# A change to a kernel

A Trainium2 kernel in raw Bass. Each change is traced through the code before it is run; then its result is given, and at the end why.

## The inputs

The reference program's inputs, by name, type and shape:

~~~text
x: float32 [32, 64, 256]
ctx_1024: float32 [32, 64, 128]
fside_BxSx2_0: float32 [32, 64, 2]
L0_xattn_Wq: float32 [256, 256]
L0_xattn_Wkv: float32 [128, 512]
L0_xattn_Wout: float32 [256, 256]
L0_xattn_bout: float32 [256]
L0_ffn_gamma: float32 [256]
L0_ffn_beta: float32 [256]
L0_ffn_mu: float32 [256, 16, 128]
L0_ffn_scale: float32 [1]
L0_ffn_W1: float32 [16, 256, 64]
L0_ffn_b1: float32 [16, 64]
L0_ffn_W2: float32 [16, 64, 256]
L0_ffn_b2: float32 [16, 256]
~~~

## The kernel

This version passes the check below. Parts that the changes do not touch are left out, as marked.

~~~python
import concourse.bass as bass
from concourse import mybir
from contextlib import ExitStack
F32 = mybir.dt.float32
F32R = mybir.dt.float32r
ALU = mybir.AluOpType
ACT = mybir.ActivationFunctionType
AX = mybir.AxisListType
P = 128
BATCH, SEQ, DIM, CDIM = 32, 64, 256, 128
TILES = BATCH * SEQ // P
KD = DIM // P
HEADS, HD = 32, 8
EXPERTS, SLOTS, HID = 16, 128, 64
ES = EXPERTS * SLOTS
AHEAD = 4
BANK = 512
LN_EPS = 1e-5
L2_EPS = 1e-12
ROPE_FREQ = (1.0, 0.01)
SAFE = 80.0
GROUPS = 4
HC = HID + 1
def wait(eng, sem, value):
    if isinstance(value, int) and value <= 0:
        return
    eng.wait_ge(sem, value)
def build(nc, x, ctx_in, pos, Wq, Wkv, Wout, bout, gamma, beta, mu, scale, W1, b1, W2, b2, out):
    ctx = ExitStack()
    with ctx:
        def sb(name, *shape, dt=F32):
            return ctx.enter_context(nc.sbuf_tensor(name, list(shape), dt))
        def split(name, *shape):
            return sb(name + "_h", *shape, dt=F32R), sb(name + "_l", *shape, dt=F32R)
        def sem(name):
            return ctx.enter_context(nc.semaphore(name))
        ident = sb("ident", P, P)
        ones = sb("ones", P, P)
        wqkv = split("wqkv", P, KD + 2, DIM)
        wo = sb("wo", P, KD, DIM)
# ... lines 41 to 58 left out
        xa = sb("xa", P, TILES, DIM)
        ctile = sb("ctile", P, 2, CDIM)
# ... lines 61 to 63 left out
        xn = sb("xn", P, 2, DIM)
        xT = split("xT", P, 3, P)
# ... lines 66 to 76 left out
        oT = sb("oT", P, DIM)
        st2 = sb("st2", P, TILES, 6)
        ln2 = sb("ln2", P, 8, TILES)
# ... lines 80 to 82 left out
        xlT = split("xlT", P, KD, P)
        eb = sb("eb", P, EXPERTS, SLOTS)
# ... lines 85 to 89 left out
        bank = [ctx.enter_context(nc.psum_tensor(f"bank{i}", [P, BANK], F32)) for i in range(8)]
# ... lines 91 to 116 left out
        w12_ready = sem("w12_ready")
        mu_ready = sem("mu_ready")
# ... lines 119 to 130 left out
        xT_filled = sem("xT_filled")
        xT_split = sem("xT_split")
# ... lines 133 to 137 left out
        v_ready = sem("v_ready")
# ... lines 139 to 145 left out
        pT_ready = sem("pT_ready")
# ... lines 147 to 150 left out
        x1_ready = sem("x1_ready")
        st2_ready = sem("st2_ready")
        var_step = sem("var_step")
        var_ready = sem("var_ready")
        r2_step = sem("r2_step")
        r2_ready = sem("r2_ready")
# ... lines 157 to 167 left out
        e_ready = sem("e_ready")
# ... lines 169 to 178 left out
        hn_ready = sem("hn_ready")
# ... lines 180 to 192 left out
        out_d = out.rearrange("b s d -> (b s) d").rearrange("(t p) d -> p t d", p=P)
        def row(v, n):
            return v.rearrange("(a d) -> a d", a=1).broadcast_to([P, n])
        PER = BANK // (2 * HC)
        HG = [range(i, min(i + PER, EXPERTS)) for i in range(0, EXPERTS, PER)]
        GG = [(HG[i][0], HG[min(i + 1, len(HG) - 1)][-1] + 1) for i in range(0, len(HG), 2)]
        HB = (4, 5, 3)
        def flat(t):
            return t[:].rearrange("p a b -> p (a b)")
        wqkv_raw = flat(pT)[:, 0:(KD + 2) * DIM].rearrange("p (k n) -> p k n", n=DIM)
        w1_raw, w2_raw = w12_raw[:, 0, :], w12_raw[:, 1, :]
        musq = [flat(eb), w12_raw[:, 0, :]]
        diag = w12_raw[:, 1, :].rearrange("p (e s) -> p e s", s=P)
# ... lines 206 to 211 left out
        XW = EXPERTS * 2 * HC
# ... lines 213 to 220 left out
            def load_ctx(t, p):
                wait(sp, xT_filled, t - 1)
                sp.dma_start(ctile[:, p, :], ctx_d[:, t, :]).then_inc(ctx_loaded[p], 16)
            def store(t, p):
                sp.wait_ge(yo_ready, t + 1)
                sp.dma_start(out_d[:, t, :], yo[:, p, :]).then_inc(stored[p], 16)
# ... lines 227 to 261 left out
        def _(pool):
# ... lines 263 to 283 left out
            def norm_x(t, p):
                g.tensor_tensor(xc[:, p, :], xa[:, t, :], ln1[:, 4, t].unsqueeze(1).broadcast_to([P, DIM]),
                                ALU.subtract).then_inc(xc_done, 1)
                pool.wait_ge(xc_done, t + 1)
                wait(pool, xT_filled, t - 1)
                g.tensor_tensor(xn[:, p, :], xc[:, p, :], ln1[:, 6, t].unsqueeze(1).broadcast_to([P, DIM]),
                                ALU.mult).then_inc(xn_ready, 1)
                g.tensor_tensor(xa[:, t, :], xa[:, t, :], boutb[:], ALU.add).then_inc(xb_ready, 1)
            def deviations(L, t0, t1, step, base, done):
                rsqrt(L[:, 5, t0:t1], L[:, 6, t0:t1], (L[:, 1, t0:t1], L[:, 3, t0:t1], L[:, 7, t0:t1]), step, base)\
                    .then_inc(done, 1)
            def split_pool(raw, halves, base, done):
                high, low = halves
                g.tensor_copy(high, raw).then_inc(split_step, 1)
                pool.wait_ge(split_step, base + 1)
                g.tensor_tensor(low, raw, high.bitcast(F32), ALU.subtract).then_inc(done, 1)
# ... lines 300 to 309 left out
            R = [mu_r[:, i, :] for i in range(5)]
# ... lines 311 to 330 left out
            split_pool(w2_raw, [flat(h) for h in w2], 3, w12_ready)
            pool.wait_ge(w12_ready, 2)
            g.memset(w12f[:, 0:XW], 0.0).then_inc(xw_step, 1)
            pool.wait_ge(xw_step, 1)
            for b in range(2):
                g.memset(xw[64 * b:64 * b + 64, :, b * HC + HID:b * HC + HC], 1.0).then_inc(xw_const, 1)
            pool.wait_ge(xw_const, 2)
            with pool.Fori(6, TILES // 2) as i:
                for p in range(2):
                    norm_x(i * 2 + p, p)
            pool.wait_ge(var_ready, 1)
            deviations(ln2, 0, TILES - 2, r2_step, 0, r2_ready)
            def affine(t, p):
                pool.wait_ge(z_ready, t + 1)
                g.tensor_tensor(xl[:, p, :], xl[:, p, :], gammab, ALU.mult).then_inc(aff_step, 1)
                pool.wait_ge(aff_step, t + 1)
                g.tensor_tensor(xl[:, p, :], xl[:, p, :], betab, ALU.add).then_inc(xl_ready, 1)
            def row_scale(t, p):
                s = sm2[:, p, :]
                pool.wait_ge(ss_clamped, t + 1)
                rsqrt(s[:, 0:1], s[:, 3:4], (s[:, 1:2], s[:, 2:3], s[:, 4:5]), rn_step, t * 6).then_inc(rn_step, 1)
                pool.wait_ge(rn_step, t * 6 + 6)
                wait(pool, e_ready, (t - 1) * 4)
                g.tensor_tensor(rn[:, p:p + 1], s[:, 3:4], scaleb[:], ALU.mult).then_inc(rn_ready, 1)
            pool.wait_ge(wb_loaded, 64)
            affine(0, 0)
            row_scale(0, 0)
            affine(1, 1)
            for t in range(2):
                row_scale(t + 1, 1 - t)
                affine(t + 2, t)
                if t == 0:
                    pool.wait_ge(var_ready, 2)
                    deviations(ln2, TILES - 2, TILES, r2_step, 5, r2_ready)
            with pool.Fori(1, TILES // 2 - 1) as i:
                for p in range(2):
                    row_scale(i * 2 + p + 1, 1 - p)
                    affine(i * 2 + p + 2, p)
            row_scale(TILES - 1, 1)
        @block.scalar
        def _(act):
# ... lines 372 to 374 left out
            act.wait_ge(wqkv_loaded, 32)
            a.copy(flat(wqkv[0]), flat(wqkv_raw)).then_inc(wqkv_step, 1)
            def exp_group(t, p, gr):
                act.wait_ge(sub_done, t * 4 + gr + 1)
                a.activation(pb[:, p, gr], pb[:, p, gr], ACT.Exp, scale=HD ** -0.5).then_inc(p_ready, 1)
            def pT_copy(t, gr):
                act.wait_ge(pT_filled, t * 4 + gr + 1)
                a.copy(pT[:, 4 * gr:4 * gr + 4, :].rearrange("p a b -> p (a b)"), bank[6 + gr % 2][:])\
                    .then_inc(pT_ready, 1)
            def v_copy(t, p):
                act.wait_ge(v_filled, t + 1)
                wait(act, o_filled, t - 1)
                for b in range(2):
                    for j in range(2):
                        src = bank[5][64 * b:64 * b + 64, 0:DIM].rearrange(
                            "p (m r j d) -> p r m j d", m=8, r=2, j=2)[:, :, :, j, :]
                        dst = vb[64 * j:64 * j + 64, p, b, :, 0:256].rearrange(
                            "p r (m c) -> p r m c", c=32)[:, :, :, 8 * j:8 * j + 8]
                        a.copy(dst, src).then_inc(v_ready, 1)
            def kq_copy(t):
                for half in range(2):
                    act.wait_ge(kq_filled, t * 3 + half + 1)
                    a.copy(kT[:, half], bank[half][:].rearrange("p (j n) -> p j n", j=4)).then_inc(kq_ready, 1)
                act.wait_ge(kq_filled, t * 3 + 3)
                a.copy(qT[:], bank[2][:, 0:DIM].rearrange("p (j n) -> p j n", j=2)).then_inc(kq_ready, 1)
            def step(s, p, before=True, after=True):
                for gr in (0, 1):
                    exp_group(s, p, gr)
                if before:
                    for gr in range(GROUPS):
                        pT_copy(s - 1, gr)
                for gr in (2, 3):
                    exp_group(s, p, gr)
                if after:
                    v_copy(s + 1, 1 - p)
                    kq_copy(s + 1)
            act.wait_ge(consts_dve, 5)
            v_copy(0, 0)
            kq_copy(0)
            step(0, 0, before=False)
            act.wait_ge(mu_loaded, 16)
            for k in range(KD):
                a.activation(musq[k], mu_raw[:, k, :], ACT.Square).then_inc(musq_ready, 1)
            step(1, 1)
            with act.Fori(1, 3) as i:
# ... lines 420 to 423 left out
                a.copy(mu_rb[:, c * BANK:(c + 1) * BANK], bank[6 + c % 2][:]).then_inc(rb_ready, 1)
            with act.Fori(3, TILES // 2 - 1) as i:
                for p in range(2):
                    step(i * 2 + p, p)
            step(TILES - 2, 0)
            step(TILES - 1, 1, after=False)
            for gr in range(GROUPS):
                pT_copy(TILES - 1, gr)
            def sumsq(t, p):
                act.wait_ge(xl_ready, t + 1)
                a.activation(sq, xl[:, p, :], ACT.Square, accum_out=ss[:, p:p + 1]).then_inc(ss_ready, 1)
            def slot_exps(t, p):
                act.wait_ge(rn_ready, t + 1)
                wait(act, es_ready, t)
                for c in range(4):
                    act.wait_ge(l_filled, t * 4 + c + 1)
                    a.activation(eb[:, 4 * c:4 * c + 4, :].rearrange("p a b -> p (a b)"), bank[c % 2][:], ACT.Exp,
                                 scale=rn[:, p:p + 1], bias=nshift[:]).then_inc(e_ready, 1)
            def eT_copy(t):
                for gr in (0, 2):
                    act.wait_ge(eT_filled, t * 4 + gr + 1)
                    a.copy(eT[:, 4 * gr:4 * gr + 4, :].rearrange("p a b -> p (a b)"),
                           bank[(6, 7, 0, 1)[gr]][:]).then_inc(eT_act, 1)
            def gelus(t):
                for i, (e0, e1) in enumerate(GG):
                    act.wait_ge(hn_ready, t * len(HG) + min(2 * i + 2, len(HG)))
                    a.activation(hb[:, e0:e1], hb[:, e0:e1], ACT.Gelu).then_inc(h_ready, 1)
            def gT_high(t):
                for c in range(2):
                    act.wait_ge(g_filled, t * 2 + c + 1)
                    a.copy(gT[0][:, 4 * c:4 * c + 4, :].rearrange("p a b -> p (a b)"), bank[(3, 6)[c]][:])\
                        .then_inc(gT_split, 1)
            def ffn_step(s, p, last=False, sums=True):
                eT_copy(s)
                gelus(s)
                if not last:
                    slot_exps(s + 1, 1 - p)
                gT_high(s)
                if sums:
                    sumsq(s + 2, p)
            act.wait_ge(shift_ready, 1)
            act.wait_ge(w12_ready, 2)
            sumsq(0, 0)
            slot_exps(0, 0)
            sumsq(1, 1)
            with act.Fori(0, TILES // 2 - 1) as i:
                for p in range(2):
                    ffn_step(i * 2 + p, p)
            ffn_step(TILES - 2, 0, sums=False)
            ffn_step(TILES - 1, 1, last=True, sums=False)
        @block.vector
        def _(dve):
# ... lines 476 to 485 left out
            def moments(st, L, t0, t1, var_scale, var_bias, step, base, done):
                L = [L[:, i, t0:t1] for i in range(8)]
                st = [st[:, t0:t1, i] for i in range(6)]
                v.tensor_tensor(L[0], st[1], st[4], ALU.add).then_inc(step, 1)
                v.tensor_tensor(L[1], st[1], st[4], ALU.subtract).then_inc(step, 1)
                v.tensor_tensor(L[2], st[2], st[5], ALU.add).then_inc(step, 1)
                dve.wait_ge(step, base + 3)
                v.tensor_scalar(L[4], L[0], 0.5, None, ALU.mult).then_inc(step, 1)
                v.tensor_tensor(L[3], L[1], L[1], ALU.mult).then_inc(step, 1)
                dve.wait_ge(step, base + 5)
                v.tensor_scalar(L[3], L[3], DIM / 4.0, None, ALU.mult).then_inc(step, 1)
                dve.wait_ge(step, base + 6)
                v.tensor_tensor(L[2], L[2], L[3], ALU.add).then_inc(step, 1)
                dve.wait_ge(step, base + 7)
                v.tensor_scalar(L[5], L[2], var_scale / DIM, var_bias, ALU.mult, ALU.add).then_inc(done, 1)
# ... lines 501 to 505 left out
            PI = 3.141592653589793
            PI32 = 3.1415925
            TURN_HI, ROUND = 6.28125, 12582912.0
            TURN_LO = 2 * PI - TURN_HI
# ... lines 510 to 514 left out
            dve.wait_ge(ang_step, 3)
            v.tensor_scalar(turns[:], ang[:], 1 / (2 * PI), ROUND, ALU.mult, ALU.add).then_inc(ang_step, 1)
            dve.wait_ge(ang_step, 4)
            v.tensor_scalar(turns[:], turns[:], ROUND, None, ALU.subtract).then_inc(ang_step, 1)
            dve.wait_ge(ang_step, 5)
            af, tf = (z[:].rearrange("p a t c f -> p (a t c f)") for z in (ang, turns))
# ... lines 521 to 523 left out
            v.scalar_tensor_tensor(out=af, in0=tf, scalar=-TURN_LO, in1=af, op0=ALU.mult, op1=ALU.add)\
                .then_inc(ang_step, 1)
            dve.wait_ge(ang_step, 7)
            v.tensor_scalar(af, af, PI32, -PI32, ALU.min, ALU.max).then_inc(ang_ready, 1)
            def xT_copy(t):
                dve.wait_ge(xT_filled, t + 1)
                v.tensor_copy(flat(xT[0]), bank[5][:, 0:3 * P]).then_inc(xT_split, 1)
                dve.wait_ge(xT_split, t + 1)
                v.tensor_tensor(flat(xT[1]), bank[5][:, 0:3 * P], flat(xT[0]).bitcast(F32), ALU.subtract)\
                    .then_inc(xT_ready, 1)
            def rope_products(t):
                dve.wait_ge(qk_filled, t + 1)
                src = bank[4][:].rearrange("p (h c) -> p h c", c=8)
                v.tensor_tensor(ra[:], src, cosb[:, t, :].unsqueeze(1).broadcast_to([P, 64, 8]), ALU.mult)\
                    .then_inc(ropeab_done, 1)
                v.tensor_tensor(rb[:], src, sinb[:, t, :].unsqueeze(1).broadcast_to([P, 64, 8]), ALU.mult)\
                    .then_inc(ropeab_done, 1)
            def rope_sums(t):
                dve.wait_ge(ropeab_done, t * 2 + 2)
                for e in range(2):
                    v.tensor_tensor(qr[:].rearrange("p (n e) -> p n e", e=2)[:, :, e],
                                    ra[:, 0:32].rearrange("p h (c e) -> p (h c) e", e=2)[:, :, e],
                                    rb[:, 0:32].rearrange("p h (c e) -> p (h c) e", e=2)[:, :, 1 - e],
                                    ALU.add).then_inc(qk_roped, 1)
                    for half in range(2):
                        dst = kz[:, half].rearrange("p (j r) -> p j r", j=4)[:, :, 0:128].rearrange(
                            "p j (g q) -> p j g q", q=32)[:, :, :, 0:8].rearrange(
                            "p j g (c e) -> p j g c e", e=2)[:, :, :, :, e]
                        ka, kb = (z[:, 32 + 16 * half:48 + 16 * half].rearrange(
                            "p (g j) (c e) -> p j g c e", j=4, e=2) for z in (ra, rb))
                        v.tensor_tensor(dst, ka[:, :, :, :, e], kb[:, :, :, :, 1 - e], ALU.add)\
                            .then_inc(qk_roped, 1)
            def softmax_max(t, gr):
                dve.wait_ge(s_filled, t * 4 + gr + 1)
                v.reduce_max(mx[:, gr, :], bank[gr][:].rearrange("p (h k) -> p h k", k=SEQ), AX.X)\
                    .then_inc(max_done, 1)
            def softmax_sub(t, p, gr):
                dve.wait_ge(max_done, t * 4 + gr + 1)
                v.tensor_tensor(pb[:, p, gr], bank[gr][:].rearrange("p (h k) -> p h k", k=SEQ),
                                mx[:, gr, :].unsqueeze(2).broadcast_to([P, 8, SEQ]), ALU.subtract)\
                    .then_inc(sub_done, 1)
            def softmax(t, p, g0):
                for gr in (g0, g0 + 1):
                    softmax_max(t, gr)
                for gr in (g0, g0 + 1):
                    softmax_sub(t, p, gr)
            def normalise(t):
                dve.wait_ge(o_filled, t + 1)
                v.reciprocal(rc[:], bank[4][:, DIM:2 * DIM]).then_inc(rc_done, 1)
                dve.wait_ge(rc_done, t + 1)
                v.tensor_tensor(oT[:], bank[4][:, 0:DIM], rc[:], ALU.mult).then_inc(oT_ready, 1)
            def residual(t):
                dve.wait_ge(a_filled, t + 1)
                dve.wait_ge(xb_ready, t + 1)
                v.tensor_tensor(xa[:, t, :], bank[6][:, 0:DIM], xa[:, t, :], ALU.add).then_inc(x1_ready, 1)
                dve.wait_ge(x1_ready, t + 1)
                v.bn_stats(st2[:, t, :], xa[:, t, :]).then_inc(st2_ready, 1)
            def step(s, p, before=True, after=True, out=True):
                if after:
                    xT_copy(s + 1)
                if out:
                    residual(s - 2)
                softmax(s, p, 0)
                if after:
                    rope_products(s + 1)
                softmax(s, p, 2)
                if after:
                    rope_sums(s + 1)
                if before:
                    normalise(s - 1)
            dve.wait_ge(wqkv_step, 1)
            v.tensor_tensor(flat(wqkv[1]), flat(wqkv_raw), flat(wqkv[0]).bitcast(F32), ALU.subtract)\
                .then_inc(wqkv_ready, 1)
            xT_copy(0)
            dve.wait_ge(sin_ready, 1)
# ... lines 599 to 612 left out
            dve.wait_ge(shift_step, 2)
            v.tensor_scalar(nshift[:], nshift[:], SAFE, 0.0, ALU.add, ALU.min).then_inc(shift_ready, 1)
            step(0, 0, before=False, out=False)
            step(1, 1, out=False)
            dve.wait_ge(x_loaded[1], 16)
            with dve.Fori(AHEAD // 4, TILES // 4) as i:
                for u in range(4):
                    v.bn_stats(st1[:, i * 4 + u, :], xa[:, i * 4 + u, :]).then_inc(st1_ready, 1)
            dve.wait_ge(st1_ready, TILES)
            moments(st1, ln1, AHEAD, TILES, 1.0, LN_EPS, var1_step, 7, var1_ready)
            dve.wait_ge(muss_ready, 1)
            v.tensor_scalar(mu_r[:, 0, :], bank[6][:, 0:EXPERTS], L2_EPS * L2_EPS, None, ALU.max)\
                .then_inc(muss_clamped, 1)
            with dve.Fori(1, TILES // 2 - 1) as i:
                for p in range(2):
                    step(i * 2 + p, p)
            step(TILES - 2, 0)
            step(TILES - 1, 1, after=False)
            dve.wait_ge(st2_ready, TILES - 2)
            moments(st2, ln2, 0, TILES - 2, 1 + LN_EPS, LN_EPS * LN_EPS, var_step, 0, var_ready)
            def center(t, p):
                wait(dve, xlT_filled, t - 1)
                v.tensor_scalar(xl[:, p, :], xa[:, t, :], ln2[:, 4, t].unsqueeze(1), ln2[:, 6, t].unsqueeze(1),
                                ALU.subtract, ALU.mult).then_inc(z_ready, 1)
            def clamp(t, p):
                dve.wait_ge(ss_ready, t + 1)
                wait(dve, rn_ready, t - 1)
                v.tensor_scalar(sm2[:, p, 0:1], ss[:, p:p + 1], L2_EPS * L2_EPS, None, ALU.max)\
                    .then_inc(ss_clamped, 1)
            def xlT_copy(t):
                dve.wait_ge(xlT_filled, t + 1)
                v.tensor_copy(flat(xlT[0]), bank[2][:, 0:DIM]).then_inc(xlT_split, 1)
                dve.wait_ge(xlT_split, t + 1)
                v.tensor_tensor(flat(xlT[1]), bank[2][:, 0:DIM], flat(xlT[0]).bitcast(F32), ALU.subtract)\
                    .then_inc(xlT_ready, 1)
            def xw_copy(t):
                for c in range(2):
                    dve.wait_ge(xw_filled, t * 2 + c + 1)
                    for b in range(2):
                        rows = slice(64 * b, 64 * b + 64)
                        v.tensor_tensor(xw[rows, 8 * c:8 * c + 8, b * HC:b * HC + HID],
                                        bank[2 + c][rows].rearrange("p (e h) -> p e h", h=HID),
                                        b1b[rows, 8 * c:8 * c + 8, :], ALU.add).then_inc(xw_ready, 1)
            def eT_copy(t, gr):
                dve.wait_ge(eT_filled, t * 4 + gr + 1)
                v.tensor_copy(eT[:, 4 * gr:4 * gr + 4, :].rearrange("p a b -> p (a b)"), bank[(6, 7, 0, 1)[gr]][:])\
                    .then_inc(eT_dve, 1)
            def sums(t, p):
                wait(dve, esT_filled, t)
                dve.wait_ge(e_ready, t * 4 + 4)
                v.reduce_sum(es[:], eb[:], AX.X).then_inc(es_ready, 1)
                dve.wait_ge(es_ready, t + 1)
                v.reduce_sum(rs[:, p, 0:1], es[:], AX.X).then_inc(rs_step, 1)
                dve.wait_ge(rs_step, t * 2 + 1)
                v.reciprocal(rs[:, p, 1:2], rs[:, p, 0:1]).then_inc(rs_step, 1)
            def hidden(t):
                for i, gr in enumerate(HG):
                    n, e0 = len(gr), gr[0]
                    dve.wait_ge(h_filled, t * len(HG) + i + 1)
                    src = bank[HB[i % 3]][:, 0:n * 2 * HC].rearrange("p (n b c) -> p n b c", b=2, c=HC)
                    v.reciprocal(rh[:, e0:e0 + n, :], src[:, :, :, HID]).then_inc(rh_done, 1)
                    dve.wait_ge(rh_done, t * len(HG) + i + 1)
                    v.tensor_tensor(hb[:, e0:e0 + n], src[:, :, :, 0:HID],
                                    rh[:, e0:e0 + n, :].unsqueeze(3).broadcast_to([P, n, 2, HID]),
                                    ALU.mult).then_inc(hn_ready, 1)
            def gT_low(t):
                dve.wait_ge(esT_filled, t + 1)
                v.tensor_copy(esT[:], bank[7][0:EXPERTS, 0:P]).then_inc(esT_ready, 1)
                for c in range(2):
                    high, low = (h[:, 4 * c:4 * c + 4, :].rearrange("p a b -> p (a b)") for h in gT)
                    dve.wait_ge(gT_split, t * 2 + c + 1)
                    v.tensor_tensor(low, bank[(3, 6)[c]][:], high.bitcast(F32), ALU.subtract).then_inc(gT_ready, 1)
            def finish(t, p):
                dve.wait_ge(y_filled, t + 1)
                dve.wait_ge(rs_step, t * 2 + 2)
                if not isinstance(t, int) or t >= 2:
                    dve.wait_ge(stored[p], (t - p) * 8)
                v.scalar_tensor_tensor(out=yo[:, p, :], in0=bank[4][:, 0:DIM], scalar=rs[:, p, 1:2], in1=xa[:, t, :],
                                       op0=ALU.mult, op1=ALU.add).then_inc(yo_ready, 1)
            def ffn_step(s, p, last=False, ahead=True):
                if not last:
                    clamp(s + 1, 1 - p)
                xw_copy(s)
                if not last:
                    xlT_copy(s + 1)
                eT_copy(s, 3)
                eT_copy(s, 1)
                hidden(s)
                if ahead:
                    center(s + 2, p)
                gT_low(s)
                if not last:
                    sums(s + 1, 1 - p)
                finish(s, p)
            residual(TILES - 2)
            dve.wait_ge(r2_ready, 1)
            center(0, 0)
            center(1, 1)
            normalise(TILES - 1)
            clamp(0, 0)
            xlT_copy(0)
            residual(TILES - 1)
            dve.wait_ge(st2_ready, TILES)
            moments(st2, ln2, TILES - 2, TILES, 1 + LN_EPS, LN_EPS * LN_EPS, var_step, 7, var_ready)
            dve.wait_ge(wb_loaded, 64)
            dve.wait_ge(xw_const, 2)
            sums(0, 0)
            ffn_step(0, 0)
            ffn_step(1, 1)
            dve.wait_ge(r2_ready, 2)
            with dve.Fori(1, TILES // 2 - 1) as i:
                for p in range(2):
                    ffn_step(i * 2 + p, p)
            ffn_step(TILES - 2, 0, ahead=False)
            ffn_step(TILES - 1, 1, last=True, ahead=False)
        @block.tensor
        def _(pe):
            mm = nc.tensor.matmul
            pe.wait_ge(consts_pool, 4)
            def mm3(o, a, b, first=True, last=True):
                mm(o, a[1], b[0], start=first, stop=False)
                mm(o, a[0], b[1], start=False, stop=False)
                return mm(o, a[0], b[0], start=False, stop=last)
            def transpose_x(t, p):
                pe.wait_ge(xn_ready, t + 1)
                pe.wait_ge(ctx_loaded[p], (t - p) * 8 + 16)
                wait(pe, v_ready, t * 4)
                for k in range(KD):
                    nc.tensor.transpose(bank[5][:, k * P:(k + 1) * P], xn[:, p, k * P:(k + 1) * P], ident[:])
                nc.tensor.transpose(bank[5][:, 2 * P:3 * P], ctile[:, p, :], ident[:]).then_inc(xT_filled, 1)
            def project_qk(t):
                pe.wait_ge(xT_ready, t + 1)
                wait(pe, oT_ready, t - 2)
                for k in range(KD):
                    mm3(bank[4][:, 0:DIM], [h[:, k, :] for h in xT], [h[:, k, :] for h in wqkv],
                        first=(k == 0), last=(k == KD - 1))
                mm3(bank[4][:, DIM:2 * DIM], [h[:, KD, :] for h in xT], [h[:, KD, :] for h in wqkv])\
                    .then_inc(qk_filled, 1)
            def project_v(t):
                mm3(bank[5][:, 0:DIM], [h[:, KD, :] for h in xT], [h[:, KD + 1, :] for h in wqkv])\
                    .then_inc(v_filled, 1)
            def transpose_kq(t):
                pe.wait_ge(qk_roped, t * 6 + 6)
                wait(pe, sub_done, t * 4)
                for half in range(2):
                    for j in range(4):
                        m = nc.tensor.transpose(bank[half][:, j * P:(j + 1) * P], kz[:, half, j * P:(j + 1) * P],
                                                ident[:])
                    m.then_inc(kq_filled, 1)
                for k in range(KD):
                    m = nc.tensor.transpose(bank[2][:, k * P:(k + 1) * P], qr[:, k * P:(k + 1) * P], ident[:])
                m.then_inc(kq_filled, 1)
            def logits(t):
                pe.wait_ge(kq_ready, t * 3 + 3)
                wait(pe, sub_done, t * 4)
                for g0 in (0, 2):
                    for half in range(2):
                        for b in range(2):
                            for g in (g0, g0 + 1):
                                rows, cols = slice(32 * g, 32 * g + 32), slice(64 * b, 64 * b + 64)
                                m = mm(bank[g][cols, 256 * half:256 * half + 256].rearrange("p (j n) -> p j n", j=4),
                                       qT[rows, half, cols], kT[rows, half, :, cols], start=True, stop=True)
                                if half and b:
                                    m.then_inc(s_filled, 1)
            def transpose_p(t, p):
                for gr in range(GROUPS):
                    pe.wait_ge(p_ready, t * 4 + gr + 1)
                    if gr == 0:
                        wait(pe, x1_ready, t)
                    if gr >= 2:
                        pe.wait_ge(pT_ready, t * 4 + gr - 1)
                    for i in range(4):
                        m = nc.tensor.transpose(bank[6 + gr % 2][:, i * P:(i + 1) * P],
                                                pb[:, p, gr, 2 * i:2 * i + 2, :].rearrange("p h k -> p (h k)"),
                                                ident[:])
                    m.then_inc(pT_filled, 1)
            def attend(t, p, roped=True):
                pe.wait_ge(pT_ready, t * 4 + 4)
                pe.wait_ge(v_ready, t * 4 + 4)
                if roped:
                    pe.wait_ge(ropeab_done, t * 2 + 6)
                else:
                    pe.wait_ge(oT_ready, t)
                for half in range(2):
                    for b in range(2):
                        for what in range(2):
                            for r in range(2):
                                for g in range(GROUPS):
                                    m_ = half * GROUPS + g
                                    c = 256 * r + 32 * m_
                                    lhs = hone[:, r, :] if what else \
                                        vb[:, p, b].rearrange("p r c -> p (r c)")[:, c:c + 32]
                                    c = what * DIM + half * P + b * 64
                                    m = mm(bank[4][32 * g:32 * g + 32, c:c + 64], lhs,
                                           pT[:, 4 * g + 2 * half + r, b * 64:b * 64 + 64],
                                           start=(r == 0), stop=(r == 1))
                m.then_inc(o_filled, 1)
            def project_out(t):
                pe.wait_ge(oT_ready, t + 1)
                for k in range(KD):
                    m = mm(bank[6][:, 0:DIM], oT[:, k * P:(k + 1) * P], wo[:, k, :], start=(k == 0), stop=(k == KD - 1))
                m.then_inc(a_filled, 1)
            def step(s, p, before=True, after=True, out=True):
                if after:
                    transpose_x(s + 1, 1 - p)
                if out:
                    project_out(s - 2)
                logits(s)
                if after:
                    project_qk(s + 1)
                if before:
                    transpose_p(s - 1, 1 - p)
                if after:
                    project_v(s + 1)
                if before:
                    attend(s - 1, 1 - p, roped=after)
                if after:
                    transpose_kq(s + 1)
            transpose_x(0, 0)
            pe.wait_ge(wqkv_ready, 1)
            project_qk(0)
            project_v(0)
            transpose_kq(0)
            step(0, 0, before=False, out=False)
            step(1, 1, out=False)
            pe.wait_ge(musq_ready, 2)
            for e in range(EXPERTS):
                for k in range(KD):
                    m = mm(bank[6][:, e:e + 1], musq[k][:, e * SLOTS:(e + 1) * SLOTS], ones[:, 0:1],
                           start=(k == 0), stop=(k == KD - 1))
            m.then_inc(muss_ready, 1)
            pe.wait_ge(muss_clamped, 1)
            pe.wait_ge(wo_loaded, 16)
            with pe.Fori(1, 3) as i:
                for p in range(2):
                    step(i * 2 + p, p)
            pe.wait_ge(diag_ready, 1)
            for c in range(4):
                if c >= 2:
                    pe.wait_ge(rb_ready, c - 1)
                mm(bank[6 + c % 2][:], ones[:], diag[:, 4 * c:4 * c + 4, :].rearrange("p e s -> p (e s)"),
                   start=True, stop=True).then_inc(rb_filled, 1)
            pe.wait_ge(rb_ready, 4)
            with pe.Fori(3, TILES // 2 - 1) as i:
                for p in range(2):
                    step(i * 2 + p, p)
            step(TILES - 2, 0)
            step(TILES - 1, 1, after=False)
            project_out(TILES - 2)
            transpose_p(TILES - 1, 1)
            attend(TILES - 1, 1, roped=False)
            def transpose_xl(t, p):
                pe.wait_ge(xl_ready, t + 1)
                wait(pe, xw_ready, t * 4 - 2)
                for k in range(KD):
                    m = nc.tensor.transpose(bank[2][:, k * P:(k + 1) * P], xl[:, p, k * P:(k + 1) * P], ident[:])
                m.then_inc(xlT_filled, 1)
            def slot_logits(t):
                pe.wait_ge(xlT_ready, t + 1)
                for c in range(4):
                    if c < 2:
                        wait(pe, (eT_act, eT_dve)[c], (t * 2, t * 2 - 1)[c])
                    else:
                        pe.wait_ge(e_ready, t * 4 + c - 1)
                    for k in range(KD):
                        m = mm3(bank[c % 2][:], [h[:, k, :] for h in xlT],
                                [h[:, k, c * BANK:(c + 1) * BANK] for h in mun], first=(k == 0), last=(k == KD - 1))
                    m.then_inc(l_filled, 1)
            def expand(t):
                for c in range(2):
                    for k in range(KD):
                        m = mm3(bank[2 + c][:], [h[:, k, :] for h in xlT],
                                [h[:, k, c * BANK:(c + 1) * BANK] for h in w1], first=(k == 0), last=(k == KD - 1))
                    m.then_inc(xw_filled, 1)
            def transpose_e(t):
                for gr in range(4):
                    pe.wait_ge(e_ready, t * 4 + gr + 1)
                    for i in range(4):
                        m = nc.tensor.transpose(bank[(6, 7, 0, 1)[gr]][:, i * P:(i + 1) * P], eb[:, 4 * gr + i, :],
                                                ident[:])
                    m.then_inc(eT_filled, 1)
            def dispatch(t):
                pe.wait_ge(xw_ready, t * 4 + 4)
                for i, gr in enumerate(HG):
                    if i == 0:
                        wait(pe, yo_ready, t)
                    if i >= 3:
                        pe.wait_ge(hn_ready, t * len(HG) + i - 2)
                    for n, e in enumerate(gr):
                        m = mm(bank[HB[i % 3]][:, n * 2 * HC:(n + 1) * 2 * HC], eb[:, e, :], xw[:, e, :],
                               start=True, stop=True)
                    m.then_inc(h_filled, 1)
            def combine(t):
                pe.wait_ge(es_ready, t + 1)
                pe.wait_ge(eT_act, t * 2 + 2)
                pe.wait_ge(eT_dve, t * 2 + 2)
                nc.tensor.transpose(bank[7][0:EXPERTS, 0:P], es[:], ident[:]).then_inc(esT_filled, 1)
                pe.wait_ge(h_ready, t * len(GG) + len(GG))
                for c in range(2):
                    for i in range(4):
                        for b in range(2):
                            for r in range(2):
                                e = 8 * c + 2 * i + r
                                m = mm((bank[3], bank[6])[c][64 * r:64 * r + 64, i * P + b * 64:i * P + b * 64 + 64],
                                       hb[:, e, b, :], eT[:, e, b * 64:b * 64 + 64], start=True, stop=True)
                    m.then_inc(g_filled, 1)
            def contract(t):
                pe.wait_ge(esT_ready, t + 1)
                mm(bank[4][:, 0:DIM], esT[:], b2s[:], start=True, stop=False)
                for i in range(EXPERTS // 2):
                    pe.wait_ge(gT_ready, t * 2 + i // 4 + 1)
                    m = mm3(bank[4][:, 0:DIM], [h[:, i, :] for h in gT], [h[:, i, :] for h in w2],
                            first=False, last=(i == EXPERTS // 2 - 1))
                m.then_inc(y_filled, 1)
            def ffn_step(s, p, last=False):
                expand(s)
                transpose_e(s)
                if not last:
                    transpose_xl(s + 1, 1 - p)
                dispatch(s)
                if not last:
                    slot_logits(s + 1)
                combine(s)
                contract(s)
            pe.wait_ge(wb_loaded, 64)
            pe.wait_ge(sub_done, TILES * 4)
            transpose_xl(0, 0)
            pe.wait_ge(mu_ready, 2)
            slot_logits(0)
            project_out(TILES - 1)
            pe.wait_ge(w12_ready, 2)
            pe.wait_ge(x1_ready, TILES)
            ffn_step(0, 0)
            ffn_step(1, 1)
            with pe.Fori(1, TILES // 2 - 1) as i:
                for p in range(2):
                    ffn_step(i * 2 + p, p)
            ffn_step(TILES - 2, 0)
            ffn_step(TILES - 1, 1, last=True)
_INS = ['x', 'ctx_1024', 'fside_BxSx2_0', 'L0_xattn_Wq', 'L0_xattn_Wkv', 'L0_xattn_Wout', 'L0_xattn_bout',
        'L0_ffn_gamma', 'L0_ffn_beta', 'L0_ffn_mu', 'L0_ffn_scale', 'L0_ffn_W1', 'L0_ffn_b1', 'L0_ffn_W2',
        'L0_ffn_b2']
def kernel(**inputs):
# ... lines 956 to 961 left out
    for name in _INS:
        a = _np.ascontiguousarray(inputs[name])
        arrays[f"in_{name}"] = a
        args.append(nc.dram_tensor(f"in_{name}", a.shape, _mybir.dt.from_np(a.dtype), kind="ExternalInput").ap())
    out = nc.dram_tensor("out", (BATCH, SEQ, DIM), F32, kind="ExternalOutput").ap()
# ... lines 967 to 970 left out
~~~

## The check

Each version is built for the chip and then run in the instruction-level simulator with its race detector on. The run must end, and the outputs must be finite and agree with the reference within bounds. A version can fail by a data race, a semaphore race, a deadlock, NaN or inf, wrong values, a read of memory that it has not written, or a refusal by the build. The simulator fills memory that was never written with NaN and refuses most reads of bytes that still belong to an earlier tile.

## Change 1, to the kernel above

~~~diff
--- before.py
+++ after.py
@@ -196,6 +196,7 @@
         PER = BANK // (2 * HC)
         HG = [range(i, min(i + PER, EXPERTS)) for i in range(0, EXPERTS, PER)]
         GG = [(HG[i][0], HG[min(i + 1, len(HG) - 1)][-1] + 1) for i in range(0, len(HG), 2)]
+        LB = (0, 1, 2, 5)
         HB = (4, 5, 3)
         def flat(t):
             return t[:].rearrange("p a b -> p (a b)")
@@ -339,7 +340,7 @@
                 for p in range(2):
                     norm_x(i * 2 + p, p)
             pool.wait_ge(var_ready, 1)
-            deviations(ln2, 0, TILES - 2, r2_step, 0, r2_ready)
+            deviations(ln2, 0, TILES - 4, r2_step, 0, r2_ready)
             def affine(t, p):
                 pool.wait_ge(z_ready, t + 1)
                 g.tensor_tensor(xl[:, p, :], xl[:, p, :], gammab, ALU.mult).then_inc(aff_step, 1)
@@ -361,7 +362,7 @@
                 affine(t + 2, t)
                 if t == 0:
                     pool.wait_ge(var_ready, 2)
-                    deviations(ln2, TILES - 2, TILES, r2_step, 5, r2_ready)
+                    deviations(ln2, TILES - 4, TILES, r2_step, 5, r2_ready)
             with pool.Fori(1, TILES // 2 - 1) as i:
                 for p in range(2):
                     row_scale(i * 2 + p + 1, 1 - p)
@@ -406,11 +407,11 @@
                 for gr in (2, 3):
                     exp_group(s, p, gr)
                 if after:
+                    kq_copy(s + 1)
                     v_copy(s + 1, 1 - p)
-                    kq_copy(s + 1)
             act.wait_ge(consts_dve, 5)
+            kq_copy(0)
             v_copy(0, 0)
-            kq_copy(0)
             step(0, 0, before=False)
             act.wait_ge(mu_loaded, 16)
             for k in range(KD):
@@ -427,8 +428,6 @@
                     step(i * 2 + p, p)
             step(TILES - 2, 0)
             step(TILES - 1, 1, after=False)
-            for gr in range(GROUPS):
-                pT_copy(TILES - 1, gr)
             def sumsq(t, p):
                 act.wait_ge(xl_ready, t + 1)
                 a.activation(sq, xl[:, p, :], ACT.Square, accum_out=ss[:, p:p + 1]).then_inc(ss_ready, 1)
@@ -437,7 +436,7 @@
                 wait(act, es_ready, t)
                 for c in range(4):
                     act.wait_ge(l_filled, t * 4 + c + 1)
-                    a.activation(eb[:, 4 * c:4 * c + 4, :].rearrange("p a b -> p (a b)"), bank[c % 2][:], ACT.Exp,
+                    a.activation(eb[:, 4 * c:4 * c + 4, :].rearrange("p a b -> p (a b)"), bank[LB[c]][:], ACT.Exp,
                                  scale=rn[:, p:p + 1], bias=nshift[:]).then_inc(e_ready, 1)
             def eT_copy(t):
                 for gr in (0, 2):
@@ -465,6 +464,8 @@
             act.wait_ge(w12_ready, 2)
             sumsq(0, 0)
             slot_exps(0, 0)
+            for gr in range(GROUPS):
+                pT_copy(TILES - 1, gr)
             sumsq(1, 1)
             with act.Fori(0, TILES // 2 - 1) as i:
                 for p in range(2):
@@ -527,9 +528,9 @@
             v.tensor_scalar(af, af, PI32, -PI32, ALU.min, ALU.max).then_inc(ang_ready, 1)
             def xT_copy(t):
                 dve.wait_ge(xT_filled, t + 1)
-                v.tensor_copy(flat(xT[0]), bank[5][:, 0:3 * P]).then_inc(xT_split, 1)
+                v.tensor_copy(flat(xT[0]), bank[7][:, 0:3 * P]).then_inc(xT_split, 1)
                 dve.wait_ge(xT_split, t + 1)
-                v.tensor_tensor(flat(xT[1]), bank[5][:, 0:3 * P], flat(xT[0]).bitcast(F32), ALU.subtract)\
+                v.tensor_tensor(flat(xT[1]), bank[7][:, 0:3 * P], flat(xT[0]).bitcast(F32), ALU.subtract)\
                     .then_inc(xT_ready, 1)
             def rope_products(t):
                 dve.wait_ge(qk_filled, t + 1)
@@ -572,23 +573,23 @@
                 v.reciprocal(rc[:], bank[4][:, DIM:2 * DIM]).then_inc(rc_done, 1)
                 dve.wait_ge(rc_done, t + 1)
                 v.tensor_tensor(oT[:], bank[4][:, 0:DIM], rc[:], ALU.mult).then_inc(oT_ready, 1)
-            def residual(t):
+            def residual(t, b=5):
                 dve.wait_ge(a_filled, t + 1)
                 dve.wait_ge(xb_ready, t + 1)
-                v.tensor_tensor(xa[:, t, :], bank[6][:, 0:DIM], xa[:, t, :], ALU.add).then_inc(x1_ready, 1)
+                v.tensor_tensor(xa[:, t, :], bank[b][:, DIM:2 * DIM], xa[:, t, :], ALU.add).then_inc(x1_ready, 1)
                 dve.wait_ge(x1_ready, t + 1)
                 v.bn_stats(st2[:, t, :], xa[:, t, :]).then_inc(st2_ready, 1)
             def step(s, p, before=True, after=True, out=True):
                 if after:
                     xT_copy(s + 1)
-                if out:
-                    residual(s - 2)
                 softmax(s, p, 0)
                 if after:
                     rope_products(s + 1)
                 softmax(s, p, 2)
                 if after:
                     rope_sums(s + 1)
+                if out:
+                    residual(s - 2)
                 if before:
                     normalise(s - 1)
             dve.wait_ge(wqkv_step, 1)
@@ -626,10 +627,9 @@
             with dve.Fori(1, TILES // 2 - 1) as i:
                 for p in range(2):
                     step(i * 2 + p, p)
+            dve.wait_ge(st2_ready, TILES - 4)
+            moments(st2, ln2, 0, TILES - 4, 1 + LN_EPS, LN_EPS * LN_EPS, var_step, 0, var_ready)
             step(TILES - 2, 0)
-            step(TILES - 1, 1, after=False)
-            dve.wait_ge(st2_ready, TILES - 2)
-            moments(st2, ln2, 0, TILES - 2, 1 + LN_EPS, LN_EPS * LN_EPS, var_step, 0, var_ready)
             def center(t, p):
                 wait(dve, xlT_filled, t - 1)
                 v.tensor_scalar(xl[:, p, :], xa[:, t, :], ln2[:, 4, t].unsqueeze(1), ln2[:, 6, t].unsqueeze(1),
@@ -667,6 +667,8 @@
                 v.reciprocal(rs[:, p, 1:2], rs[:, p, 0:1]).then_inc(rs_step, 1)
             def hidden(t):
                 for i, gr in enumerate(HG):
+                    if i == 3:
+                        eT_copy(t, 3)
                     n, e0 = len(gr), gr[0]
                     dve.wait_ge(h_filled, t * len(HG) + i + 1)
                     src = bank[HB[i % 3]][:, 0:n * 2 * HC].rearrange("p (n b c) -> p n b c", b=2, c=HC)
@@ -695,28 +697,31 @@
                 xw_copy(s)
                 if not last:
                     xlT_copy(s + 1)
-                eT_copy(s, 3)
+                hidden(s)
                 eT_copy(s, 1)
-                hidden(s)
                 if ahead:
                     center(s + 2, p)
                 gT_low(s)
                 if not last:
                     sums(s + 1, 1 - p)
                 finish(s, p)
-            residual(TILES - 2)
+            softmax(TILES - 1, 1, 0)
+            softmax(TILES - 1, 1, 2)
             dve.wait_ge(r2_ready, 1)
             center(0, 0)
             center(1, 1)
-            normalise(TILES - 1)
+            residual(TILES - 3)
+            xlT_copy(0)
             clamp(0, 0)
-            xlT_copy(0)
-            residual(TILES - 1)
-            dve.wait_ge(st2_ready, TILES)
-            moments(st2, ln2, TILES - 2, TILES, 1 + LN_EPS, LN_EPS * LN_EPS, var_step, 7, var_ready)
+            normalise(TILES - 2)
+            residual(TILES - 2, 3)
             dve.wait_ge(wb_loaded, 64)
             dve.wait_ge(xw_const, 2)
             sums(0, 0)
+            normalise(TILES - 1)
+            residual(TILES - 1, 6)
+            dve.wait_ge(st2_ready, TILES)
+            moments(st2, ln2, TILES - 4, TILES, 1 + LN_EPS, LN_EPS * LN_EPS, var_step, 7, var_ready)
             ffn_step(0, 0)
             ffn_step(1, 1)
             dve.wait_ge(r2_ready, 2)
@@ -736,10 +741,10 @@
             def transpose_x(t, p):
                 pe.wait_ge(xn_ready, t + 1)
                 pe.wait_ge(ctx_loaded[p], (t - p) * 8 + 16)
-                wait(pe, v_ready, t * 4)
+                wait(pe, pT_ready, (t - 2) * 4)
                 for k in range(KD):
-                    nc.tensor.transpose(bank[5][:, k * P:(k + 1) * P], xn[:, p, k * P:(k + 1) * P], ident[:])
-                nc.tensor.transpose(bank[5][:, 2 * P:3 * P], ctile[:, p, :], ident[:]).then_inc(xT_filled, 1)
+                    nc.tensor.transpose(bank[7][:, k * P:(k + 1) * P], xn[:, p, k * P:(k + 1) * P], ident[:])
+                nc.tensor.transpose(bank[7][:, 2 * P:3 * P], ctile[:, p, :], ident[:]).then_inc(xT_filled, 1)
             def project_qk(t):
                 pe.wait_ge(xT_ready, t + 1)
                 wait(pe, oT_ready, t - 2)
@@ -749,6 +754,7 @@
                 mm3(bank[4][:, DIM:2 * DIM], [h[:, KD, :] for h in xT], [h[:, KD, :] for h in wqkv])\
                     .then_inc(qk_filled, 1)
             def project_v(t):
+                wait(pe, v_ready, t * 4)
                 mm3(bank[5][:, 0:DIM], [h[:, KD, :] for h in xT], [h[:, KD + 1, :] for h in wqkv])\
                     .then_inc(v_filled, 1)
             def transpose_kq(t):
@@ -777,8 +783,6 @@
             def transpose_p(t, p):
                 for gr in range(GROUPS):
                     pe.wait_ge(p_ready, t * 4 + gr + 1)
-                    if gr == 0:
-                        wait(pe, x1_ready, t)
                     if gr >= 2:
                         pe.wait_ge(pT_ready, t * 4 + gr - 1)
                     for i in range(4):
@@ -807,19 +811,20 @@
                                            pT[:, 4 * g + 2 * half + r, b * 64:b * 64 + 64],
                                            start=(r == 0), stop=(r == 1))
                 m.then_inc(o_filled, 1)
-            def project_out(t):
+            def project_out(t, b=5):
                 pe.wait_ge(oT_ready, t + 1)
+                wait(pe, x1_ready, t)
                 for k in range(KD):
-                    m = mm(bank[6][:, 0:DIM], oT[:, k * P:(k + 1) * P], wo[:, k, :], start=(k == 0), stop=(k == KD - 1))
+                    m = mm(bank[b][:, DIM:2 * DIM], oT[:, k * P:(k + 1) * P], wo[:, k, :], start=(k == 0), stop=(k == KD - 1))
                 m.then_inc(a_filled, 1)
             def step(s, p, before=True, after=True, out=True):
                 if after:
                     transpose_x(s + 1, 1 - p)
-                if out:
-                    project_out(s - 2)
                 logits(s)
                 if after:
                     project_qk(s + 1)
+                if out:
+                    project_out(s - 2)
                 if before:
                     transpose_p(s - 1, 1 - p)
                 if after:
@@ -857,10 +862,6 @@
                 for p in range(2):
                     step(i * 2 + p, p)
             step(TILES - 2, 0)
-            step(TILES - 1, 1, after=False)
-            project_out(TILES - 2)
-            transpose_p(TILES - 1, 1)
-            attend(TILES - 1, 1, roped=False)
             def transpose_xl(t, p):
                 pe.wait_ge(xl_ready, t + 1)
                 wait(pe, xw_ready, t * 4 - 2)
@@ -872,13 +873,14 @@
                 for c in range(4):
                     if c < 2:
                         wait(pe, (eT_act, eT_dve)[c], (t * 2, t * 2 - 1)[c])
-                    else:
-                        pe.wait_ge(e_ready, t * 4 + c - 1)
+                    elif c == 3:
+                        wait(pe, hn_ready, (t - 1) * len(HG) + 5)
                     for k in range(KD):
-                        m = mm3(bank[c % 2][:], [h[:, k, :] for h in xlT],
+                        m = mm3(bank[LB[c]][:], [h[:, k, :] for h in xlT],
                                 [h[:, k, c * BANK:(c + 1) * BANK] for h in mun], first=(k == 0), last=(k == KD - 1))
                     m.then_inc(l_filled, 1)
             def expand(t):
+                pe.wait_ge(e_ready, t * 4 + 3)
                 for c in range(2):
                     for k in range(KD):
                         m = mm3(bank[2 + c][:], [h[:, k, :] for h in xlT],
@@ -924,8 +926,9 @@
                     m = mm3(bank[4][:, 0:DIM], [h[:, i, :] for h in gT], [h[:, i, :] for h in w2],
                             first=False, last=(i == EXPERTS // 2 - 1))
                 m.then_inc(y_filled, 1)
-            def ffn_step(s, p, last=False):
-                expand(s)
+            def ffn_step(s, p, last=False, expanded=False):
+                if not expanded:
+                    expand(s)
                 transpose_e(s)
                 if not last:
                     transpose_xl(s + 1, 1 - p)
@@ -935,14 +938,24 @@
                 combine(s)
                 contract(s)
             pe.wait_ge(wb_loaded, 64)
+            pe.wait_ge(mu_ready, 2)
+            pe.wait_ge(w12_ready, 2)
+            logits(TILES - 1)
+            project_out(TILES - 3)
+            transpose_p(TILES - 2, 0)
             pe.wait_ge(sub_done, TILES * 4)
             transpose_xl(0, 0)
-            pe.wait_ge(mu_ready, 2)
+            attend(TILES - 2, 0, roped=False)
+            pe.wait_ge(x1_ready, TILES - 2)
             slot_logits(0)
-            project_out(TILES - 1)
-            pe.wait_ge(w12_ready, 2)
+            project_out(TILES - 2, 3)
+            transpose_p(TILES - 1, 1)
+            attend(TILES - 1, 1, roped=False)
+            pe.wait_ge(x1_ready, TILES - 1)
+            expand(0)
+            project_out(TILES - 1, 6)
             pe.wait_ge(x1_ready, TILES)
-            ffn_step(0, 0)
+            ffn_step(0, 0, expanded=True)
             ffn_step(1, 1)
             with pe.Fori(1, TILES // 2 - 1) as i:
                 for p in range(2):
~~~

### Trace

1. Hunks in order.
- `LB = (0, 1, 2, 5)`: slot-logit banks, used in `slot_exps` and `slot_logits`.
- Pool: the `ln2` `deviations` split moves from 14+2 to 12+4 tiles.
- ACT: `kq_copy` now comes before `v_copy`; `pT_copy(15)` moves behind `slot_exps(0)`.
- DVE: `xT_copy` reads bank 7; `residual` reads `bank[b][:, DIM:2 * DIM]` (default bank 5) and runs after `rope_sums`; moments, `hidden`/`eT_copy` and the tail are reordered.
- PE: `transpose_x` writes bank 7 behind `pT_ready`; the `v_ready` wait moves to `project_v`; `transpose_p` loses its `x1_ready` wait; `project_out` writes the upper half of bank 5 (bank 3 or 6 in the tail) behind `x1_ready`; `slot_logits`, `expand` and the tail change.

2. Constants: TILES=16, HC=65, PER=512//130=3, so HG has 6 groups and GG has 3.

3. Is bank 7 safe for xT? `transpose_x(t)` waits `pT_ready >= (t-2)*4`. In step s, t=s+1, so tiles 0..s-2 have been copied out; the last `transpose_p` issued was of tile s-2. At s=2 the value is 4; at s=14 it is 52. Later `transpose_p(s-1)` writes bank 7 behind `project_qk(s+1)`, which waits `xT_ready`. The `rb_filled` matmuls follow `attend`, which waits all `pT_ready`, and later steps follow `rb_ready` 4. Bank 7 is covered.

4. Does dropping `x1_ready` expose bank 6? Only pT groups 0 and 2, the muss matmuls and rb use it in the main loop. `attend(s-2)` waited `pT_ready` before `transpose_p(s-1)`, and `muss_clamped` is waited. The default residual has left that bank. Closed.

5. Split of moments: `dve.wait_ge(st2_ready, TILES - 4)` needs 12; steps up to 13 issue `residual(0..11)`. Var steps use bases 0 and 7, and the column ranges 0:12 and 12:16 are disjoint. `center(12)` comes after `r2_ready` 2. The body of `rsqrt` is left out; its step base is unchanged.

6. Can the tail deadlock? PE: `logits(15)` needs `kq_ready` 48, given by ACT step 14. `project_out(13)` needs `oT_ready` 14 from `normalise(13)` in DVE step 14 and `x1_ready` 13 from `residual(12)`. `transpose_p(14)` groups 2 and 3 need `pT_copy`, which follows exp groups 0,1 of tile 15, fed by `softmax(15,1,0)`. `transpose_xl(0)` needs `center(0)` and `affine(0)`. `x1_ready` 14 comes from `residual(13)`. `slot_logits(0)` needs `xlT_copy(0)`; it no longer waits on the exps between banks. `project_out(14,3)` needs `normalise(14)`, fed by `attend(14)`. `transpose_p(15)` groups 2,3 need ACT past `slot_exps(0)`, whose `rn_ready` 1 comes from `clamp(0)` and `row_scale(0)`. `expand(0)` needs `e_ready` 3. `project_out(15,6)` needs `normalise(15)` after `sums(0)`, which needs `e_ready` 4. No cycle appears. What the loads behind `wb_loaded` wait for is left out, so their new position ahead of `logits(15)` stays unresolved.

7. FFN: `slot_logits(t)` c=1 waits `eT_dve >= 2t-1`; the first DVE copy is still gr 3, bank 1. It now sits at i==3 in `hidden`, ahead of the hn that PE needs there; `transpose_e` already ran, so no cycle. c=3 on bank 5 waits `hn_ready >= (t-1)*6+5`, exactly group 4, the last reader of HB[1]=5; at t=0 the value is -1 and skipped, with `x1_ready` 14 covering `residual(13)`. c=2 on bank 2 follows `xlT_ready`. `expand` writes banks 2,3 behind `e_ready` 4t+3. Closed.

8. Is `oT` safe? `normalise(s-1)` follows `residual(s-2)`, which waits `a_filled` s-1, so `project_out(s-2)` has finished reading. Sound.

9. Bank 5 in the main loop now has two tenants: v in columns 0:256 and the output projection in 256:512. Can `residual(s-2)` read while PE writes v? PE in step s issues `project_out(s-2)`, `transpose_p(s-1)`, then `project_v(s+1)`. The last waits only `wait(pe, v_ready, t * 4)`, an ACT count for the previous v. DVE in step s runs `residual(s-2)` after both softmax halves and `rope_sums(s+1)`. `transpose_p(s-1)` group 2 needs `pT_copy(s-1)`, which needs only `sub_done` for the first two groups of tile s. With s=2: `project_v(3)` needs `v_ready` 12 and PE order; `residual(0)` needs `a_filled` 1, `xb_ready` 1 and DVE order. Neither waits for the other. `x1_ready` is next tested by `project_out(1)` in step 3, after `project_v(3)`. So a PE write of bank 5, all partitions, and a DVE read of bank 5, all partitions, are unordered. The bytes are disjoint.

10. Do disjoint columns rescue it? The Trainium skill's PSUM page says TensorE writes and VectorE or ScalarE accesses collide per bank and 32-partition quadrant, disjoint columns included, raising an error and giving bad reads. They do not.

11. Is the ACT side ordered? `v_copy(s)` reads bank 5 columns 0:256, now after `kq_copy(s)`. PE `logits(s)` waits `kq_ready` 3s+3, which formerly implied `v_copy(s)` had been issued earlier on ACT. `project_out(s-2)` then waits `oT_ready` s-1 and `x1_ready` s-2, and never `v_ready` for tile s. At s=2, `project_out(0)` waits `oT_ready` 1 and no x1 value, while `v_copy(2)` may be reading bank 5 for its four copies. `project_qk(3)` before it waits `xT_ready` 4, a DVE count. This second pair, PE write against ACT read, is unordered as well.

12. Could accumulation be damaged instead? `project_out` uses start on k=0 and finishes before `project_v` starts, on one PE queue; its `first_mm` clears bits of bank 5, not data. No group is open across the other, so values alone survive in byte terms.

13. Weighing: semaphore counts, slot-logit banks and tail order hold on the printed lines. The fault met first is the shared bank 5 from step 2 on: `project_out(0)` against `v_copy(2)`, and `project_v(3)` against `residual(0)`, with no ordering wait. A detector that works by bank should report it; one that works by bytes alone would see disjoint columns and let it through. The forecast is a PSUM bank conflict, with that doubt left.

Verdict before the run: it fails with a data race (chance of passing: 40 in 100).

### Result

The version failed with a data race.

~~~text
PsumBankConflict: PSUM bank conflict (core 0): PE WRITE(bank5) and the earlier Activation READ(bank5) both use PSUM bank 5, partitions 0-31, and nothing orders them: the earlier instruction is Activation instruction #35 and engine PE is only synchronized with Activation instructions through #33.
Prior Instruction I-635 : ACT TensorCopy out=[dt.float32@vb_set+139272:[[2176, 64], [272, 2], [32, 8], [1, 8]]] in=[dt.float32@bank5_set+8:[[512, 64], [16, 2], [32, 8], [1, 8]]]  update:S[v_ready]++1
Current Instruction I-2397 :  PE Matmult wait:S[x1_ready]>=R[PE_tmp_2394] out=[dt.float32@bank5_set+256:[[512, 128], [1, 256]]] in=[dt.float32@wo_set:[[512, 128], [1, 256]], dt.float32@oT_set:[[256, 128], [1, 128]]] start_tensor_calc=True stop_tensor_calc=False tile_size=(128, 128) tile_position=(0, 0) 
~~~

## Trying a fix

Steps 11 and 9 found this. The message is step 11's pair: PE's bank 5 write at +256 is `project_out`, against Activation #35, a `v_copy` read bumping `v_ready`; PE knows only #33. Both pairs need waits: `v_ready` in `project_out`, and `x1_ready` in `project_v` for step 9's `residual`.

~~~diff
--- before.py
+++ after.py
@@ -755,4 +755,5 @@
                     .then_inc(qk_filled, 1)
             def project_v(t):
+                wait(pe, x1_ready, t - 2)
                 wait(pe, v_ready, t * 4)
                 mm3(bank[5][:, 0:DIM], [h[:, KD, :] for h in xT], [h[:, KD + 1, :] for h in wqkv])\
@@ -813,4 +814,6 @@
                 m.then_inc(o_filled, 1)
             def project_out(t, b=5):
+                if b == 5:
+                    pe.wait_ge(v_ready, (t + 3) * 4)
                 pe.wait_ge(oT_ready, t + 1)
                 wait(pe, x1_ready, t)
~~~

`project_out(s - 2)` now waits for all four copies of `v_copy(s)`, and `project_v(s + 1)` for `residual(s - 2)`. Both producers depend only on earlier PE work, so no cycle appears. `project_out(13)` asks for 64, the final `v_ready`; tiles 14 and 15 use banks 3 and 6 and skip that wait. The open risk is the early `wb_loaded` wait, whose loads are left out, or a hidden tail fault; passing is more likely. Chance of passing: 82 in 100.

The patched version passed the check.

The run confirms that with both waits the printed pair is ordered and the tail ends. It was not run on a chip. This cures the fault; it gives up overlap of `project_out` with `v_copy`, and of `project_v` with `residual`. No run tested the `x1_ready` wait alone. The forecast's "depend only on earlier PE work" is false: `residual` also waits for `xb_ready` from Pool.

## Why change 1 failed

The deciding rule is that engines collide per PSUM bank and 32-partition quadrant, disjoint columns included. The check applies it, and the Trainium skill's PSUM page agrees.

In the kernel before the change, `project_out` used bank 6, and `v_copy` preceded `kq_copy`, so the `kq_ready` wait in `logits` covered the v reads too. The change took away both protections, and also the `v_ready` wait in `transpose_x`, which came ahead of `project_out`: it moved to `project_v`, behind `project_out`.

On a chip an overlap gives `PSUM_COLLISION` and wrong reads (not run).

The trace in hindsight. The forecast was right. Steps 10 and 11 decided it: the rule on disjoint columns, and the pair that the check reported. One detail of step 11 is false: `project_out(0)` does test `x1_ready`. In the loop `t` is not a Python int, so `wait` emits the wait, as the message shows; its value is 0 there, so it orders nothing.

Steps 3, 5 and 7 hold when recounted: `pT_ready` 4 and 52, residuals 0 to 11, hn index 4.

Step 9's pair, `project_v(3)` against `residual(0)`, holds in the code too, though the message does not report it. The patched version orders it with `x1_ready` 1.

The result settles step 13's doubt: the detector goes by bank. Step 6 left the loads behind `wb_loaded` open because they are unprinted. The patched version keeps that wait ahead of `logits(15)` and does not deadlock.

To carry over. When a change moves an output into the unused columns of an occupied PSUM bank, or reorders copies whose semaphore also covered a neighbour, check that each access of another engine to that bank in the same 32-partition quadrant is ordered with the new write, directly or through other waits, whatever the columns.
